# A change to a kernel

A Trainium2 kernel in raw Bass. Each change is traced through the code before it is run; then its result is given, and at the end why.

## The inputs

From the reference program:

~~~python
kernel_name = 'mk_flamingo_gated_d4_seqx_r8_118cc3'
~~~

The reference program's inputs, by name, type and shape:

~~~text
x: float32 [32, 64, 128]
ctx_768: float32 [32, 64, 96]
g_xattn: float32 [4]
g_ffn: float32 [4]
L0_xattn_W_d2v: float32 [128, 96]
L0_xattn_b_d2v: float32 [128]
L0_xattn_W_img: float32 [128, 128]
L0_xattn_b_img: float32 [128]
L0_xattn_W_txt: float32 [128, 128]
L0_xattn_b_txt: float32 [128]
L0_xattn_W_att0: float32 [64, 128]
L0_xattn_b_att0: float32 [64]
L0_xattn_W_att1: float32 [64, 128]
L0_xattn_b_att1: float32 [64]
L0_xattn_W_f1: float32 [512, 256]
L0_xattn_b_f1: float32 [512]
L0_xattn_W_f2: float32 [128, 512]
L0_xattn_b_f2: float32 [128]
L0_ffn_w_gate: float32 [384, 128]
L0_ffn_w_up: float32 [384, 128]
L0_ffn_w_down: float32 [128, 384]
L1_xattn_W_Q: float32 [128, 128]
L1_xattn_W_K: float32 [96, 128]
L1_xattn_W_V: float32 [96, 128]
L1_xattn_W_O: float32 [128, 128]
L1_xattn_ln_lat_g: float32 [128]
L1_xattn_ln_lat_b: float32 [128]
L1_xattn_ln_in_g: float32 [96]
L1_xattn_ln_in_b: float32 [96]
L1_ffn_switch_w: float32 [128, 8]
L1_ffn_switch_b: float32 [8]
L1_ffn_w1: float32 [8, 128, 512]
L1_ffn_b1: float32 [8, 512]
L1_ffn_w2: float32 [8, 512, 128]
L1_ffn_b2: float32 [8, 128]
L2_xattn_Wq: float32 [128, 128]
L2_xattn_bq: float32 [128]
L2_xattn_Wk: float32 [96, 128]
L2_xattn_bk: float32 [128]
L2_xattn_Wv: float32 [96, 128]
L2_xattn_bv: float32 [128]
L2_xattn_Wo: float32 [128, 128]
L2_xattn_bo: float32 [128]
L2_ffn_ln1_g: float32 [128]
L2_ffn_ln1_b: float32 [128]
L2_ffn_attn_w: float32 [128, 128]
L2_ffn_ln2_g: float32 [128]
L2_ffn_ln2_b: float32 [128]
L2_ffn_gate_w: float32 [8, 128]
L2_ffn_gate_proj: float32 [8, 512, 128]
L2_ffn_up_proj: float32 [8, 512, 128]
L2_ffn_down_proj: float32 [8, 128, 512]
L3_xattn_Wq: float32 [128, 1024]
L3_xattn_Wk: float32 [96, 1024]
L3_xattn_Wv: float32 [96, 1024]
L3_xattn_Wo: float32 [1024, 128]
L3_xattn_bo: float32 [128]
L3_ffn_gate_w: float32 [128, 8]
L3_ffn_gate_b: float32 [8]
L3_ffn_w1: float32 [8, 128, 512]
L3_ffn_b1: float32 [8, 512]
L3_ffn_w2: float32 [8, 512, 128]
L3_ffn_b2: float32 [8, 128]
~~~

## The kernel

This version passes the check below. Parts that the changes do not touch are left out, as marked.

~~~python
from contextlib import ExitStack
import numpy as np
import concourse.bass as bass
from concourse import mybir
F32 = mybir.dt.float32
BF16 = mybir.dt.bfloat16
I32 = mybir.dt.int32
U32 = mybir.dt.uint32
ALU = mybir.AluOpType
ACT = mybir.ActivationFunctionType
AX = mybir.AxisListType
RED = bass.bass_isa.ReduceOp
P = 128
B, S, D, C = 32, 64, 128, 96
T = B * S
NT = T // P
NG = B // 4
GT = 4 * S
CH = 512
NC = T // CH
E = 8
F = 512
NF = F // P
I0 = 384
NI = I0 // P
BLK = 32
EPS = 1e-5
TABLE = 14080
ARENA = TABLE + 3 * E * F
MAGIC = 1.5 * 2.0 ** 23
TOPK = {1: 1, 2: 2, 3: 2}
NQ = {l: -(-(TOPK[l] * NT + E - 1) // 4) * 4 for l in TOPK}
QB = {l: sum(NQ[m] for m in TOPK if m < l) for l in TOPK}
HMM = {1: 1, 2: 2, 3: 1}
HB = {l: sum(NQ[m] * HMM[m] for m in TOPK if m < l) for l in TOPK}
KB = {l: sum(TOPK[m] for m in TOPK if m < l) for l in TOPK}
GB = {l: NG * (l - 1) for l in TOPK}
UB = {l: 4 * GB[l] for l in TOPK}
WE = {1: 2 * F + D + NF, 2: 3 * F, 3: 2 * F + D + NF}
UNITS = 4
LAYERS = 4
class Own:
    def __init__(self, eng, sem, default):
        self.eng, self.sem, self.default = eng, sem, default
        self.base, self.n, self.pending = {}, {}, []
    def __call__(self, ins, name=None, by=1):
        name = name or self.default
        ins.then_inc(self.sem(name), by)
        self.add(name, by)
        return ins
    def add(self, name, by):
        self.n[name] = self.n.get(name, 0) + by
        if name not in self.pending:
            self.pending.append(name)
    def wait(self):
        for name in self.pending:
            self.eng.wait_ge(self.sem(name), self.base.get(name, 0) + self.n[name])
        self.pending = []
    def enter(self, i, steps):
        self.outer, self.steps = dict(self.n), steps
        for name, k in steps.items():
            self.base[name] = self.n.get(name, 0) + i * k
            self.n[name] = 0
    def leave(self, turns):
        for name, k in self.steps.items():
            assert self.n[name] == k, (name, self.n[name], k)
            self.n[name] = self.outer.get(name, 0) + turns * k
        self.base, self.pending = {}, list(self.steps)
def flamingo_kernel(nc, a, out, last=8):
    ctx = ExitStack()
    with ctx:
        def sb(name, shape, dt=F32):
            return ctx.enter_context(nc.sbuf_tensor(name, shape, dt))
        sems = {}
        def sem(name):
            if name not in sems:
                sems[name] = ctx.enter_context(nc.semaphore(name))
            return sems[name]
        ps = ctx.enter_context(nc.psum_tensor("ps", [P, 8, CH], F32))
        ident = sb("ident", [P, P])
        identb = sb("identb", [P, P], BF16)
        ones = sb("ones", [1, P])
        headmask = {1: sb("headmask1", [P, 2]), 2: sb("headmask2", [P, 4])}
        gates = sb("gates", [P, 8])
        invcount = sb("invcount", [P, 7])
        before = sb("before", [P, P], BF16)
        onesb = sb("onesb", [P, P], BF16)
        zero = sb("zero", [P, D])
        tile_i = sb("tile_i", [1, max(NQ.values())], I32)
        tile_f = sb("tile_f", [1, max(NQ.values())])
        rank = sb("rank", [P, E])
        x = sb("x", [P, NT, D])
        xh = sb("xh", [P, NT, D])
        xnT = sb("xnT", [P, T])
        ctxT = sb("ctxT", [C, T])
        ctxnT = sb("ctxnT", [C, T])
        bst = sb("bst", [P, NT, 6])
        mv = sb("mv", [P, NT, 2])
        st1 = sb("st1", [P, NT])
        st2 = sb("st2", [P, NT])
        rstd = sb("rstd", [P, NT])
        rstd2 = sb("rstd2", [P, NT])
        arena = sb("arena", [P, ARENA])
        def view(lo, n, p=P):
            return arena[0:p, lo:lo + n]
        W0 = [("d2v", 0, 96), ("img", 96, 128), ("txt", 224, 128), ("att0", 352, 128), ("att1", 480, 128),
              ("f1", 608, 1024), ("f2", 1632, 512)]
        COUNT0 = [P * C, P * P, P * P, P * P, P * P, 512 * 256, 512 * P]
        w0 = sb("w0", [P, 2144])
        q0 = sb("q0", [P, 2144], BF16)
        q0T = sb("q0T", [P, 17, P], BF16)
        wsum = sb("wsum", [P, 7])
        wtot = sb("wtot", [P, 7])
        wscale = sb("wscale", [P, 7])
        whalf = sb("whalf", [P, 7])
        wnhalf = sb("wnhalf", [P, 7])
        bias0 = sb("bias0", [P, 9])
        batt = sb("batt", [P, 2, P])
        bf2 = sb("bf2", [P, P])
        amax = sb("amax", [P, 16])
        amaxp = sb("amaxp", [P, 1])
        amaxg = sb("amaxg", [P, 1])
        iscale = sb("iscale", [P, 1])
        irecip = sb("irecip", [P, 1])
        oscale = sb("oscale", [P, 4])
        wff = sb("wff", [P, 9, P])
        wffs = sb("wffs", [P, 36])
        wffr = sb("wffr", [P, 36])
        wffT = sb("wffT", [P, 9, P])
        WIN = {1: P, 2: P, 3: 1024}
        HEADS = {1: 8, 2: 16, 3: 16}
        wq = {l: sb(f"wq{l}", [P, WIN[l]]) for l in (1, 2, 3)}
        wk = {l: sb(f"wk{l}", [C, WIN[l]]) for l in (1, 2, 3)}
        wv = {l: sb(f"wv{l}", [C, WIN[l]]) for l in (1, 2, 3)}
        wo = {1: sb("wo1", [P, 1, P]), 2: sb("wo2", [P, 1, P]), 3: sb("wo3", [P, 8, P])}
        bqk = sb("bqk", [P, 2])
        rows = sb("rows", [1, 3, P])
        lng = sb("lng", [P, 8])
        gw = {1: sb("gw1", [P, E]), 2: sb("gw2", [P, E]), 3: sb("gw3", [P, E])}
        gwn = sb("gwn", [E, P])
        gb = sb("gb", [1, 2, E])
        attw = sb("attw", [P, P])
        attwT = sb("attwT", [P, P])
        lg = sb("lg", [P, NT, E])
        oh1 = sb("oh1", [P, NT, E])
        oh2 = sb("oh2", [P, NT, E])
        ohb = sb("ohb", [P, NT * E], BF16)
        tmpe = sb("tmpe", [P, NT, E])
        tiles_a = sb("tiles_a", [P, 2 * E])
        tiles_b = sb("tiles_b", [P, 2 * E])
        firstrow = sb("firstrow", [P, E])
        rowf = sb("rowf", [P, NT])
        row = sb("row", [P, 2, NT], U32)
        reached = sb("reached", [1, max(NQ.values()), E])
        expert_f = sb("expert_f", [1, max(NQ.values())])
        expert_of = sb("expert_of", [1, max(NQ.values())], I32)
        v1 = sb("v1", [P, NT])
        v2 = sb("v2", [P, NT])
        v3 = sb("v3", [P, NT])
        sorted_x = nc.dram_tensor("sorted_x", (max(NQ.values()) * P, D), F32, kind="Internal").ap()
        sorted_y = nc.dram_tensor("sorted_y", (max(NQ.values()) * P, D), F32, kind="Internal").ap()
        loads = {}
        N_PAR = {}
        block = ctx.enter_context(nc.Block())
        def table(l):
            return view(TABLE, E * WE[l]).rearrange("p (e n) -> p e n", e=E)
        hT = view(0, 1024).rearrange("p (u f t) -> p u f t", u=2, f=NF)
        sg = view(1024, 1024).rearrange("p (u t) -> p u t", u=2)
        xq = view(2048, 512).rearrange("p (s d) -> p s d", s=4)
        xqT = view(2560, 256).rearrange("p (u t) -> p u t", u=2)
        wst = view(2816, 4 * 3 * F).rearrange("p (s n) -> p s n", s=4)
        yall = view(8960, max(NQ.values()) * D).rearrange("p (q d) -> p q d", d=D)
        ytok = view(8960, 2 * NT * D).rearrange("p (k j d) -> p k j d", k=2, d=D)
        hres = view(0, 2048).rearrange("p (j d) -> p j d", d=D)
        @block.sync
        def _(sp):
            def load(dst, src, s):
                loads[s.name] = loads.get(s.name, 0) + 1
                sp.dma_start(dst, src, allow_slow_non_contiguous=True).then_inc(s, 16)
            xr = a["x"].rearrange("b s d -> (b s) d").rearrange("(j p) d -> p j d", p=P)
            cr = a["ctx_768"].rearrange("b s d -> (b s) d").rearrange("(j p) d -> p j d", p=P)
            load(x[:, :, :], xr, sem("loaded_x"))
            load(view(0, NT * C).rearrange("p (j d) -> p j d", d=C), cr, sem("loaded_ctx"))
            w = sem("loaded_w0")
            load(w0[:, 0:96], a["L0_xattn_W_d2v"], w)
            load(w0[:, 96:224], a["L0_xattn_W_img"], w)
            load(w0[:, 224:352], a["L0_xattn_W_txt"], w)
            for i, nm in enumerate(("L0_xattn_W_att0", "L0_xattn_W_att1")):
                for h in range(2):
                    load(w0[64 * h:64 * h + 64, 352 + 128 * i:480 + 128 * i], a[nm], w)
            load(w0[:, 608:1632].rearrange("p (c n) -> p c n", c=4),
                 a["L0_xattn_W_f1"].rearrange("(c p) n -> p c n", p=P), w)
            load(w0[:, 1632:2144], a["L0_xattn_W_f2"], w)
            def col(v):
                return v.rearrange("(p o) -> p o", o=1)
            for i, nm in enumerate(("b_d2v", "b_img", "b_txt")):
                load(bias0[:, i:i + 1], col(a["L0_xattn_" + nm]), w)
            for i, nm in enumerate(("L0_xattn_b_att0", "L0_xattn_b_att1")):
                for h in range(2):
                    load(bias0[64 * h:64 * h + 64, 3 + i:4 + i], col(a[nm]), w)
                    load(batt[:, i, 64 * h:64 * h + 64], a[nm].rearrange("(o n) -> o n", o=1).partition_broadcast(P), w)
            load(bias0[:, 5:9], a["L0_xattn_b_f1"].rearrange("(f p) -> p f", p=P), w)
            load(bf2[:, :], a["L0_xattn_b_f2"].rearrange("(o n) -> o n", o=1).partition_broadcast(P), w)
            load(gates[:, 0:4], a["g_xattn"].rearrange("(o n) -> o n", o=1).partition_broadcast(P), w)
            load(gates[:, 4:8], a["g_ffn"].rearrange("(o n) -> o n", o=1).partition_broadcast(P), w)
            for i, nm in enumerate(("w_gate", "w_up")):
                load(wff[:, 3 * i:3 * i + 3, :], a["L0_ffn_" + nm].rearrange("(c p) n -> p c n", p=P), sem("loaded_wff"))
            load(wff[:, 6:9, :], a["L0_ffn_w_down"].rearrange("p (c n) -> p c n", c=3), sem("loaded_wff"))
            r = sem("loaded_rest")
# ... lines 210 to 239 left out
            for l in (1, 2, 3):
                if last < 2 * l + 2:
                    continue
                t, par = table(l), sem("loaded_experts")
# ... lines 244 to 263 left out
                def load_tile(i, s_):
                    rows_ = sorted_x[bass.ds((4 * i + s_) * P, P), :] if not isinstance(i, int) else \
                        sorted_x[(4 * i + s_) * P:(4 * i + s_ + 1) * P, :]
                    sp.dma_start(xq[:, s_, :], rows_).then_inc(sem(f"xq_loaded{s_}"), 16)
                def store_tiles(i):
                    sp.wait_ge(sem("y_taken"), QB[l] + 4 * i + 6)
                    if isinstance(i, int):
                        dst, src = sorted_y[4 * i * P:4 * (i + 1) * P, :], yall[:, 4 * i:4 * i + 4, :]
                    else:
                        dst, src = sorted_y[bass.ds(i * 4 * P, 4 * P), :], yall[:, bass.ds(4 * i, 4), :]
                    sp.dma_start(dst.rearrange("(q p) d -> p q d", p=P), src).then_inc(sem("y_stored"), 16)
# ... lines 275 to 315 left out
        NSUB = {1: 2, 2: 4}
# ... lines 317 to 344 left out
        SCALE = {0: 128.0 ** -0.5, 1: 0.25, 2: 8.0 ** -0.5, 3: 0.125}
        CLAMP = 10000.0 / SCALE[2]
        SQRTS = {"one": 1, "two": 2, "both": 2}
        norms = []
        plan = [("one", "ctx"), ("one", "x")]
        if last >= 2: plan += [("one", "x")]
        if last >= 3: plan += [("two", "x")]
        if last >= 4: plan += [("one", "x")]
        if last >= 5: plan += [("one", "x")]
        if last >= 6: plan += [("both", "x"), ("one", "h")]
        if last >= 7: plan += [("one", "x")]
        if last >= 8: plan += [("one", "x")]
        sq_before = [sum(SQRTS[k] for k, _ in plan[:i]) for i in range(len(plan) + 1)]
        @block.gpsimd
        def _(g):
# ... lines 360 to 377 left out
            own.wait()
            own(g.tensor_copy(identb[:, :], ident[:, :]), "constants")
            def sum_rows():
                g.wait_ge(sem("wsum_ready"), 1)
                g.partition_all_reduce(wtot[:, :], wsum[:, :], P, RED.add).then_inc(sem("wtot_ready"), 1)
            sum_rows()
            n_max = 6 + (5 if last >= 2 else 0)
            for k in range(n_max):
                g.wait_ge(sem("amaxp_ready"), k + 1)
                g.partition_all_reduce(amaxg[:, :], amaxp[:, :], P, RED.max).then_inc(sem("amaxg_ready"), 1)
            for l in (1, 2, 3):
                if last < 2 * l + 1:
                    continue
                src = ctxnT if l == 1 else ctxT
# ... lines 392 to 395 left out
                with g.Fori(0, NG) as i:
                    g.wait_ge(sem(f"v_mm_{l}"), 4 * i + 4 if l == 3 else i + 1)
                    g.tensor_copy(ctxs[:, :], src[:, bass.ds(i * GT, GT)]).then_inc(sem("ctx_staged"), 1)
                if last < 2 * l + 2:
                    continue
                if l == 1:
# ... lines 402 to 413 left out
        def _(v):
            own = Own(v, sem, "vec_own")
            k_norm = [0]
            k_max = [0]
            def normalise(src, width, kind, outs, then=None):
# ... lines 419 to 423 left out
                own.wait()
                k = sq_before[k_norm[0]]
                v.tensor_scalar(st1[:, :], mv[:, :, 1], EPS, None, ALU.add).then_inc(sem("var_ready"), 1)
                v.wait_ge(sem("sd_ready"), k + 1)
                own(v.reciprocal(rstd[:, :], st2[:, :]))
                own.wait()
                last_r = rstd
                if kind != "one":
# ... lines 432 to 435 left out
                    v.tensor_scalar(st1[:, :], rstd2[:, :], EPS, None, ALU.add).then_inc(sem("var_ready"), 1)
                    v.wait_ge(sem("sd_ready"), k + 2)
                    own(v.reciprocal(rstd2[:, :], st2[:, :]))
                    own.wait()
# ... lines 440 to 442 left out
                for j in range(NT):
# ... lines 444 to 446 left out
                    v.tensor_scalar(outs[0][:, j, :], src[:, j, :], mv[:, j, 0:1], last_r[:, j:j + 1],
                                    ALU.subtract, ALU.mult).then_inc(sem("norm_ready"), 1)
                k_norm[0] += 1
            def scale_from(parts, floor, levels):
                own.wait()
                v.tensor_reduce(amaxp[:, :], parts, AX.X, ALU.max, apply_absolute_value=True).then_inc(sem("amaxp_ready"), 1)
                k_max[0] += 1
                v.wait_ge(sem("amaxg_ready"), k_max[0])
                if floor == 1e-8:
                    own(v.tensor_scalar(iscale[:, :], amaxg[:, :], floor, 1.0 / levels, ALU.max, ALU.mult))
                else:
                    own(v.tensor_scalar(iscale[:, :], amaxg[:, :], 1.0 / levels, floor, ALU.mult, ALU.max))
                own.wait()
                own(v.reciprocal(irecip[:, :], iscale[:, :]))
                own.wait()
            def quantise(dst, src, scratch):
                own(v.tensor_scalar(scratch, src, irecip[:, 0:1], MAGIC, ALU.mult, ALU.add))
                own.wait()
                own(v.tensor_scalar(dst, scratch, MAGIC, None, ALU.subtract))
            def out_scale(i, w):
                own(v.tensor_tensor(oscale[:, i:i + 1], iscale[:, :], wscale[:, w:w + 1], ALU.mult))
# ... lines 468 to 527 left out
            def chunk_maxima(buf, name, base=0, n=NC):
                for c in range(n):
                    v.wait_ge(sem(name), base + c + 1)
                    own(v.tensor_reduce(amax[:, c:c + 1], buf(c), AX.X, ALU.max, apply_absolute_value=True))
# ... lines 532 to 609 left out
            def add_tiles(name, scalar, banks=(0, 1), base=0):
                for c in range(NC):
                    v.wait_ge(sem(name), c + 1)
                    own(v.scalar_tensor_tensor(x[:, 4 * c:4 * c + 4, :],
                                               ps[:, banks[c % 2], :].rearrange("p (j d) -> p j d", d=D), scalar,
                                               x[:, 4 * c:4 * c + 4, :], ALU.mult, ALU.add), name + "_used")
                own.wait()
            add_tiles("f2_mm", oscale[:, 2:3])
            def finish():
                own.wait()
                v.sem_inc(sem("x_final"), 1)
            if last == 1:
                return finish()
            normalise(x, D, "one", [xh])
# ... lines 624 to 627 left out
            def requantise(buf, name=None):
                own(v.tensor_scalar(buf, buf, irecip[:, 0:1], MAGIC, ALU.mult, ALU.add))
                own.wait()
                own(v.tensor_scalar(buf, buf, MAGIC, iscale[:, 0:1], ALU.subtract, ALU.mult), name)
# ... lines 632 to 667 left out
            add_tiles("down_mm", gates[:, 4:5])
            if last == 2:
                return finish()
            def attention(l):
# ... lines 672 to 692 left out
                def weigh(i, u):
                    n = 2 * sub
                    p_ = t["p"][:, u, 0:w].rearrange("p (n s) -> p n s", s=S)
                    v.wait_ge(sem("s_exp"), UNITS * i + (UB[l] + u + 1))
                    own(v.tensor_reduce(t["sum"][:, u, 0:n], p_, AX.X, ALU.add))
                    own.wait()
                    own(v.reciprocal(t["rec"][:, u, 0:n], t["sum"][:, u, 0:n]))
                    own.wait()
                    v.tensor_tensor(p_, p_, t["rec"][:, u, 0:n].unsqueeze(2).to_broadcast([P, n, S]),
                                    ALU.mult).then_inc(sem("prob"), 1)
# ... lines 703 to 715 left out
                def outputs(i, quartet):
                    v.wait_ge(sem(f"av_mm_{l}"), 2 * i + (quartet + 1))
                    o_ = t["o"].rearrange("p (k h c s) -> p k h c s", k=8, h=2, c=2)
                    for hh in range(2):
                        own(v.tensor_copy(o_[:, 4 * quartet:4 * quartet + 4, hh, 1, :],
                                          ps[:, 5, :].rearrange("p (k h s) -> p k h s", k=4, h=2)[:, :, hh, :]),
                            f"o_half_{l}")
# ... lines 723 to 757 left out
            def one_hot(dst, val, vmax):
                bc = lambda q: q[:, :].unsqueeze(2).to_broadcast([P, NT, E])
                own(v.tensor_reduce(vmax[:, :], val[:, :, :], AX.X, ALU.max))
                own.wait()
                own(v.tensor_tensor(dst[:, :, :], val[:, :, :], bc(vmax), ALU.is_equal))
                own.wait()
                own(v.tensor_tensor(dst[:, :, :], dst[:, :, :], rank[:, :].unsqueeze(1).to_broadcast([P, NT, E]), ALU.mult))
                own.wait()
                own(v.tensor_reduce(v3[:, :], dst[:, :, :], AX.X, ALU.max))
                own.wait()
                own(v.tensor_tensor(dst[:, :, :], dst[:, :, :], bc(v3), ALU.is_equal))
                own.wait()
# ... lines 770 to 834 left out
                def stage(i, s_):
                    e = v.value_load(expert_of[0:1, 4 * i + s_:4 * i + s_ + 1] if isinstance(i, int) else
                                     expert_of[0:1, bass.ds(4 * i + s_, 1)], min_val=0, max_val=E - 1)
                    if not (isinstance(i, int) and 4 * i + s_ < 4):
                        v.wait_ge(sem("y_mm"), 4 * i + (QB[l] + s_ - 3))
                        v.wait_ge(sem("y_taken"), 4 * i + (QB[l] + s_ - 1))
                    v.tensor_copy(wst[:, s_ % 4, 0:WE[l]].unsqueeze(1), table(l)[:, bass.ds(e, 1), :]
                                  ).then_inc(sem("w_staged"), 1)
                def take_output(i, s_):
                    v.wait_ge(sem("y_mm"), 4 * i + (QB[l] + s_ + 1))
                    y = yall[:, 4 * i + s_, :] if isinstance(i, int) else \
                        yall[:, bass.ds(4 * i + s_, 1), :].rearrange("p o d -> p (o d)")
                    src = ps[:, 4 + s_ % 2, 0:P]
                    if l == 2:
                        ins = v.tensor_copy(y, src)
                    else:
                        ins = v.tensor_tensor(y, src, wst[:, s_ % 4, 2 * F:2 * F + D], ALU.add)
                    ins.then_inc(sem("y_taken"), 1)
                def turn(i, first=False, final=False):
                    for s_ in range(4):
                        if not (final and s_ >= 2):
                            stage(i, s_ + 2)
                        if l == 2:
                            v.wait_ge(sem("h_mm"), 8 * i + (HB[l] + 2 * s_ + 2))
                            v.wait_ge(sem("silu_ready"), 4 * i + (s_ + 1))
                            v.tensor_tensor(hT[:, s_ % 2, :, :].rearrange("p f t -> p (f t)"), sg[:, s_ % 2, :], ps[:, 2 + s_ % 2, :], ALU.mult
                                            ).then_inc(sem("gated_ready"), 1)
                        if not (first and s_ == 0):
                            take_output(i, s_ - 1)
# ... lines 864 to 883 left out
            for l in (1, 2, 3):
                normalise(x, D, "two" if l == 1 else "one", [xh])
                v.sem_inc(sem("att_open"), 1)
                attention(l)
                if last == 2 * l + 1:
                    return finish()
                if l != 2:
# ... lines 891 to 901 left out
                experts(l)
                if last == 2 * l + 2:
                    return finish()
        @block.scalar
        def _(s):
            own = Own(s, sem, "act_own")
            k_norm = [0]
            m_tr = [0]
            def deviations(kind="one"):
                for _ in range(SQRTS[kind]):
                    k_norm[0] += 1
                    s.wait_ge(sem("var_ready"), k_norm[0])
                    s.activation(st2[:, :], st1[:, :], ACT.Sqrt).then_inc(sem("sd_ready"), 1)
            def to_feature(dst, w=P, g=None, b=None):
                m = m_tr[0]
                for c in range(NC):
                    s.wait_ge(sem("norm_T"), NC * m + c + 1)
                    o, i_ = dst[0:w, CH * c:CH * c + CH], ps[0:w, c % 2, :]
                    if g is None:
                        ins = s.copy(o, i_)
                    else:
                        ins = s.activation(o, i_, ACT.Identity, bias=b, scale=g)
                    ins.then_inc(sem("norm_feature"), 1)
                m_tr[0] += 1
            s.wait_ge(sem("loaded_w0"), 16 * N_W0)
            s.activation(gates[:, :], gates[:, :], ACT.Tanh).then_inc(sem("gates_ready"), 1)
            for n in range(3):
# ... lines 929 to 931 left out
                if n == 0:
                    own(s.copy(q0T[0:C, 0, :], src[0:C, 0, :]))
                    s.copy(q0T[:, 1:8, :], src[:, 1:8, :]).then_inc(sem("q0T_ready"), 1)
                else:
                    s.copy(q0T[:, 8 * n:8 * n + k, :], src[:, 0:k, :]).then_inc(sem("q0T_ready"), 1)
            for n in range(3):
                k = min(4, 9 - 4 * n)
# ... lines 939 to 947 left out
            def linear(base, name, dst, sc, bi, banks=4):
                for c in range(NC):
                    s.wait_ge(sem("lin0"), base + c + 1)
                    s.activation(dst[:, CH * c:CH * c + CH], ps[:, 4 + c, :], ACT.Identity, bias=bias0[:, bi:bi + 1],
                                 scale=oscale[:, sc:sc + 1]).then_inc(sem(name), 1)
# ... lines 953 to 981 left out
            for n in range(NF * NC):
                f, c = n // NC, n % NC
                s.wait_ge(sem("f1_mm"), n + 1)
                s.activation(h0[:, f, CH * c:CH * c + CH], ps[:, n % 4, :], ACT.Relu, bias=bias0[:, 5 + f:6 + f],
                             scale=oscale[:, 1:2]).then_inc(sem("h0_ready"), 1)
            if last == 1:
                return
            deviations()
            to_feature(xnT)
            for w, buf in ((0, gate0), (1, up0)):
                for n in range(NI * NC):
# ... lines 993 to 995 left out
                    if w == 1 and c == NC - 1:
                        s.wait_ge(sem("gu_quant"), f + 1)
                        s.activation(sig0[:, f, :], gate0[:, f, :], ACT.Sigmoid).then_inc(sem("sig_ready"), 1)
            if last == 2:
                return
            def attention(l):
# ... lines 1002 to 1004 left out
                def expo(i, u):
                    s.wait_ge(sem(f"s_sub_{l}"), UNITS * i + (u + 3))
                    p_ = t["p"][:, u, 0:w]
                    s.activation(p_, p_, ACT.Exp, scale=SCALE[l]).then_inc(sem("s_exp"), 1)
                def probT(i, u):
                    s.wait_ge(sem("pT_mm"), UNITS * i + (UB[l] + u + 1))
                    s.copy(t["pt"][:, u % 2, 0:sub, :], ps[:, 2 + u % 2, 0:sub * P].rearrange("p (h n) -> p h n", n=P)
                           ).then_inc(sem("pT_ready"), 1)
# ... lines 1013 to 1039 left out
                def outputs(i, quartet):
                    s.wait_ge(sem(f"av_mm_{l}"), 2 * i + (quartet + 1))
                    o_ = t["o"].rearrange("p (k h c s) -> p k h c s", k=8, h=2, c=2)
                    for hh in range(2):
                        s.copy(o_[:, 4 * quartet:4 * quartet + 4, hh, 0, :],
                               ps[:, 4, :].rearrange("p (k h s) -> p k h s", k=4, h=2)[:, :, hh, :]
                               ).then_inc(sem(f"o_other_{l}"), 1)
                def narrow(i, u):
                    if l == 3:
                        return
                    s.wait_ge(sem(f"av_mm_{l}"), UNITS * i + (u + 1))
                    for c in range(2):
                        ins = s.copy(t["o"][32 * u:32 * u + 32, 0:GT].rearrange("p (h c s) -> p h c s", h=2, c=2)[:, :, c, :],
                                     ps[32 * c:32 * c + 32, 4 + u % 2, 0:P].rearrange("p (h s) -> p h s", h=2))
                    ins.then_inc(sem(f"o_other_{l}"), 1)
# ... lines 1055 to 1098 left out
                def operand(i, s_):
                    s.wait_ge(sem("xq_T"), 4 * i + (QB[l] + s_ + 1))
                    o, src = xqT[:, s_ % 2, :], ps[:, 6 + s_ % 2, 0:P]
                    if l == 2:
                        ins = s.activation(o, src, ACT.Identity, bias=lng[:, 7:8], scale=lng[:, 6:7])
                    else:
                        ins = s.copy(o, src)
                    ins.then_inc(sem("xqT_ready"), 1)
                def hidden(i, s_):
                    if l == 2:
                        s.wait_ge(sem("h_mm"), 8 * i + (HB[l] + 2 * s_ + 1))
                        s.activation(sg[:, s_ % 2, :], ps[:, s_ % 2, :], ACT.Silu).then_inc(sem("silu_ready"), 1)
                        return
                    b1 = wst[:, s_ % 4, 2 * F + D:2 * F + D + NF]
                    s.wait_ge(sem("h_mm"), 4 * i + (HB[l] + s_ + 1))
                    for f in range(NF):
                        s.activation(hT[:, s_ % 2, f, :], ps[:, s_ % 2, P * f:P * f + P], fn, bias=b1[:, f:f + 1]
                                     ).then_inc(sem("hidden_ready"), 1)
                operand(0, 0)
                turns = NQ[l] // 4
                def turn(i, final=False):
                    for s_ in range(4):
                        if not (final and s_ == 3):
                            operand(i, s_ + 1)
                        hidden(i, s_)
# ... lines 1124 to 1126 left out
            for l in (1, 2, 3):
# ... lines 1128 to 1132 left out
                attention(l)
                if last == 2 * l + 1:
                    return
                if l == 2:
# ... lines 1137 to 1147 left out
                experts(l)
                if last == 2 * l + 2:
                    return
        @block.tensor
        def _(t_):
            pe = t_
            m_tr = [0]
            k_norm = [0]
            def tiles_T(src, w, wait, feature):
                m = m_tr[0]
                for c in range(NC):
                    if c >= 2:
                        pe.wait_ge(sem("norm_feature"), feature + c - 1)
                    for k in range(4):
                        j = 4 * c + k
                        if wait:
                            pe.wait_ge(sem("norm_ready"), NT * k_norm[0] + j + 1)
                        ins = pe.transpose(ps[0:w, c % 2, P * k:P * k + P], src[:, j, :], ident[:, :])
                    ins.then_inc(sem("norm_T"), 1)
                m_tr[0] += 1
                if wait:
                    k_norm[0] += 1
            pe.wait_ge(sem("constants"), 1)
            pe.wait_ge(sem("q0_ready"), 1)
            for n in range(17):
                src = q0[:, 0:96] if n == 0 else q0[:, 96 + 128 * (n - 1):96 + 128 * n]
                o = ps[0:src.shape[1], n // 8, :].bitcast(BF16)[:, P * (n % 8):P * (n % 8) + P]
                ins = pe.transpose(o, src, identb[:, :])
                if n % 8 == 7 or n == 16:
                    ins.then_inc(sem("q0_T"), 1)
            pe.wait_ge(sem("wff_ready"), 1)
            for n in range(9):
                ins = pe.transpose(ps[:, 3 + n // 4, P * (n % 4):P * (n % 4) + P], wff[:, n, :], ident[:, :])
                if n % 4 == 3 or n == 8:
                    ins.then_inc(sem("wff_T"), 1)
            pe.wait_ge(sem("loaded_ctx"), 16)
            pe.wait_ge(sem("q0T_ready"), 3)
            tiles_T(ctok, C, False, 0)
            def bf_tiles_T(src, w, name):
                for j in range(NT):
                    o = ps[0:w, 2 + j // 8, :].bitcast(BF16)[:, P * (j % 8):P * (j % 8) + P]
                    ins = pe.transpose(o, src[:, j, :], identb[:, :])
                    if j % 8 == 7:
                        ins.then_inc(sem(name), 1)
            pe.wait_ge(sem("qctx_ready"), 1)
            bf_tiles_T(qctx, C, "qctx_T")
            pe.wait_ge(sem("qctxT_ready"), 2)
            pe.wait_ge(sem("wffT_ready"), 3)
            for c in range(NC):
                pe.matmul(ps[:, 4 + c, :], q0T[0:C, 0, :], qT[0:C, CH * c:CH * c + CH], start=True, stop=True
                          ).then_inc(sem("lin0"), 1)
            pe.wait_ge(sem("norm_feature"), NC)
            for c in range(NC):
                if c >= 2:
                    pe.wait_ge(sem("norm_feature"), NC + 2 * (c - 1))
                for k in range(4):
                    j = 4 * c + k
                    pe.wait_ge(sem("norm_ready"), j + 1)
                    ins = pe.transpose(ps[0:C, c % 2, P * k:P * k + P], xh[:, j, 0:C], ident[:, :])
                ins.then_inc(sem("norm_T"), 1)
            m_tr[0] = 2
            k_norm[0] = 2
            pe.wait_ge(sem("qtok_ready"), 1)
            bf_tiles_T(qtok, D, "qtok_T")
            pe.wait_ge(sem("qtokT_ready"), 2)
            pe.wait_ge(sem("act0_ready"), NC)
            for c in range(NC):
                pe.matmul(ps[:, 4 + c, :], q0T[:, 2, :], qT[:, CH * c:CH * c + CH], start=True, stop=True
                          ).then_inc(sem("lin0"), 1)
            pe.wait_ge(sem("fused0_ready"), NC)
            pe.wait_ge(sem("qT_ready"), 1)
            for c in range(NC):
                pe.matmul(ps[:, 4 + c, :], q0T[:, 1, :], qT[:, CH * c:CH * c + CH], start=True, stop=True
                          ).then_inc(sem("lin0"), 1)
            pe.wait_ge(sem("act0_ready"), 3 * NC)
            pe.wait_ge(sem("qT_ready"), 2)
            for r in range(2):
                for c in range(NC):
                    if r:
                        pe.wait_ge(sem("kT_ready"), c + 1)
                    pe.matmul(ps[:, c, :], q0T[:, 3 + r, :], qT[:, CH * c:CH * c + CH], start=True, stop=True
                              ).then_inc(sem("lin0"), 1)
                for c in range(NC):
                    if r:
                        pe.wait_ge(sem("ktok_ready"), c + 1)
                    for k in range(4):
                        j = 4 * c + k
                        ins = pe.matmul(ps[:, 4 + c, P * k:P * k + P], qT[:, P * j:P * j + P], q0T[:, 3 + r, :],
                                        start=True, stop=True)
                    ins.then_inc(sem("ktok_mm"), 1)
            pe.wait_ge(sem("kT_ready"), 2 * NC)
            pe.wait_ge(sem("ktok_ready"), 2 * NC)
            for r in range(2):
                if r:
                    pe.wait_ge(sem("fused_ready"), 4)
                for g in range(NG):
                    for c in range(2):
                        for hh in range(2):
                            b = 4 * g + 2 * hh + c
                            n = 2 * (g % 4) + c
                            ins = pe.matmul(ps[64 * hh:64 * hh + 64, g // 4, S * n:S * n + S],
                                            fused[:, S * b:S * b + S], kT[r][:, S * b:S * b + S], start=True, stop=True)
                    if g % 4 == 3:
                        ins.then_inc(sem("s0_mm"), 1)
                for u in range(2):
                    pe.wait_ge(sem("s0_prob"), 2 * r + u + 1)
                    for g in range(4):
                        ins = pe.transpose(ps[:, 2 + u, P * g:P * g + P], prob[:, 512 * u + P * g:512 * u + P * g + P],
                                           ident[:, :])
                    ins.then_inc(sem("pT0_mm"), 1)
                for u in range(2):
                    pe.wait_ge(sem("probT0_ready"), 2 * r + u + 1)
                    for c in range(2):
                        for g in range(4):
                            for hh in range(2):
                                j = 2 * (4 * u + g) + hh
                                n = 2 * g + hh
                                ins = pe.matmul(ps[:, 4 + 2 * u + c, S * n:S * n + S],
                                                ktok[r][64 * c:64 * c + 64, j, :],
                                                probT[64 * c:64 * c + 64, 4 * u + g, 64 * hh:64 * hh + 64],
                                                start=True, stop=True)
                        ins.then_inc(sem("av0_mm"), 1)
            pe.wait_ge(sem("qT_ready"), 3)
            for n in range(NF * NC):
                f, c = n // NC, n % NC
                if n >= 4:
                    pe.wait_ge(sem("h0_ready"), n - 3)
                pe.matmul(ps[:, n % 4, :], q0T[:, 5 + 2 * f, :], qT[:, CH * c:CH * c + CH], start=True, stop=False)
                pe.matmul(ps[:, n % 4, :], q0T[:, 6 + 2 * f, :],
                          qavg[:, 8 * c:8 * c + 8].unsqueeze(2).to_broadcast([P, 8, S]),
                          start=False, stop=True).then_inc(sem("f1_mm"), 1)
            def token_products(name, n, lhsT, rhs):
                for c in range(NC):
                    if c >= 2:
                        pe.wait_ge(sem(name + "_used"), c - 1)
                    for k in range(4):
                        j = 4 * c + k
                        for f in range(n):
                            ins = pe.matmul(ps[:, c % 2, P * k:P * k + P], lhsT(f, j), rhs(f), start=(f == 0),
                                            stop=(f == n - 1))
                    ins.then_inc(sem(name), 1)
            pe.wait_ge(sem("qh_ready"), NF)
            pe.wait_ge(sem("h0_ready"), NF * NC)
            token_products("f2_mm", NF, lambda f, j: qh[:, f, P * j:P * j + P], lambda f: q0T[:, 13 + f, :])
            if last == 1:
                return
            pe.wait_ge(sem("xq_ready"), 1)
            feature = [3 * NC]
            def norm_T():
                tiles_T(xh, D, True, feature[0])
                feature[0] += NC
                pe.wait_ge(sem("norm_feature"), feature[0])
            norm_T()
            for w in range(2):
                for n in range(NI * NC):
                    f, c = n // NC, n % NC
                    if n + w >= 4 or w:
                        pe.wait_ge(sem("gu_ready"), NI * NC * w + n - 3)
                    pe.matmul(ps[:, n % 4, :], wffT[:, 3 * w + f, :], xnT[:, CH * c:CH * c + CH], start=True, stop=True
                              ).then_inc(sem("gu_mm"), 1)
            pe.wait_ge(sem("o_ready"), 1)
            token_products("down_mm", NI, lambda f, j: gate0[:, f, P * j:P * j + P], lambda f: wffT[:, 6 + f, :])
            if last == 2:
                return
            def attention(l):
                t = att(l)
                d = WIN[l] // HEADS[l]
                sub = 4 if l != 1 else 2
                nkk = {1: 2, 2: 4, 3: 4}[l]
                def apart():
                    pe.sem_inc(sem("waited"), 1)
                def at_group(src, i):
                    return src[:, i * GT:i * GT + GT] if isinstance(i, int) else src[:, bass.ds(i * GT, GT)]
                def queries_keys(i):
                    xg = at_group(xnT, i)
                    cg = at_group(ctxnT if l == 1 else ctxT, i)
                    if l != 3:
                        if not (isinstance(i, int) and i == 0):
                            pe.wait_ge(sem(f"x_added_{l}"), i)
                        pe.matmul(ps[:, 6, 0:GT], wq[l][:, :], xg, start=True, stop=True).then_inc(sem(f"q_mm_{l}"), 1)
                        pe.matmul(ps[:, 7, 0:GT], wk[l][:, :], cg, start=True, stop=True).then_inc(sem(f"k_mm_{l}"), 1)
                        return
                    for j in range(4):
                        if j >= 2:
                            pe.wait_ge(sem(f"q_ready_{l}"), 4 * i + (j - 1))
                        for k in range(2):
                            n = 2 * j + k
                            ins = pe.matmul(ps[:, 6 + j % 2, GT * k:GT * k + GT], wq[l][:, P * n:P * n + P], xg,
                                            start=True, stop=True)
                        ins.then_inc(sem(f"q_mm_{l}"), 1)
                    for j in range(4):
                        if j < 2:
                            pe.wait_ge(sem(f"q_ready_{l}"), 4 * i + (j + 3))
                        else:
                            pe.wait_ge(sem(f"k_ready_{l}"), 4 * i + (j - 1))
                        for k in range(2):
                            n = 2 * j + k
                            ins = pe.matmul(ps[:, 6 + j % 2, GT * k:GT * k + GT], wk[l][:, P * n:P * n + P], cg,
                                            start=True, stop=True)
                        ins.then_inc(sem(f"k_mm_{l}"), 1)
                def value_rows(i):
                    pe.wait_ge(sem("ctx_staged"), i + (GB[l] + 1))
                    if l != 3:
                        for hh in range(2):
                            o = ps[:, 7, P * hh:P * hh + P]
                            ins = pe.matmul(o, ctxs[:, P * hh:P * hh + P], wv[l][:, :], start=True, stop=(l == 1))
                            if l == 2:
                                ins = pe.matmul(o, ones[:, :], rows[:, 0, :], start=False, stop=True)
                        ins.then_inc(sem(f"v_mm_{l}"), 1)
                        return
                    for j in range(4):
                        if j == 1:
                            pe.wait_ge(sem(f"x_added_{l}"), i + 1)
                        elif j > 1:
                            pe.wait_ge(sem(f"v_ready_{l}"), 4 * i + (j - 1))
                        hh, half = j // 2, j % 2
                        pe.matmul(ps[:, 7 - j % 2, :], ctxs[:, P * hh:P * hh + P], wv[l][:, 512 * half:512 * half + 512],
                                  start=True, stop=True).then_inc(sem(f"v_mm_{l}"), 1)
                def scores(i, u):
                    pe.wait_ge(sem(f"s_sub_{l}"), UNITS * i + (u + 1))
                    if u == 0:
                        pe.wait_ge(sem(f"q_ready_{l}"), (4 if l == 3 else 1) * (i + 1))
                        pe.wait_ge(sem(f"k_ready_{l}"), nkk * (i + 1))
                    apart()
                    for c in range(2):
                        for hh in range(2):
                            lo = S * (2 * hh + c)
                            if l != 3:
                                r = 32 * u
                                o = ps[64 * hh:64 * hh + 64, u % 2, 0:2 * sub * S]
                                ins = pe.matmul(o.rearrange("p (h c s) -> p h c s", c=2, s=S)[:, :, c, :], t["q"][r:r + 32, 0, lo:lo + S],
                                                t["k"][r:r + 32, :, lo:lo + S], start=True, stop=True)
                            else:
                                r = 64 * (u % 2)
                                for k in range(4):
                                    ch = 4 * (u // 2) + k
                                    ins = pe.matmul(ps[64 * hh:64 * hh + 64, u % 2, S * (2 * k + c):S * (2 * k + c) + S],
                                                    t["q"][r:r + 64, ch, lo:lo + S], t["k"][r:r + 64, ch, lo:lo + S],
                                                    start=True, stop=True)
                    ins.then_inc(sem("s_mm"), 1)
                def turn(i, u):
                    pe.wait_ge(sem("prob"), UNITS * i + (UB[l] + u + 1))
                    for k in range(sub):
                        ins = pe.transpose(ps[:, 2 + u % 2, P * k:P * k + P], t["p"][:, u, P * k:P * k + P], ident[:, :])
                    ins.then_inc(sem("pT_mm"), 1)
                def values(i, u):
                    pe.wait_ge(sem("pT_ready"), UNITS * i + (UB[l] + u + 1))
                    if l != 3:
                        pe.wait_ge(sem(f"o_other_{l}"), UNITS * i + (u + 1))
                        for hh in range(2):
                            for k in range(sub):
                                ins = pe.matmul(ps[0:64, 4 + u % 2, S * hh:S * hh + S],
                                                t["v"][:, 4 * hh + u, 64 * k:64 * k + 64],
                                                t["pt"][:, u % 2, k, S * hh:S * hh + S], start=(k == 0), stop=(k == sub - 1))
                        ins.then_inc(sem(f"av_mm_{l}"), 1)
                        return
                    apart()
                    for c in range(2):
                        r = 64 * c
                        for hh in range(2):
                            for k in range(sub):
                                pt = t["pt"][r:r + 64, u % 2, k, 64 * hh:64 * hh + 64]
                                h = 2 * (4 * (u // 2) + k) + u % 2
                                q = 64 * (u % 2)
                                o = ps[q:q + 64, 4 + c, P * k + S * hh:P * k + S * hh + S]
                                ins = pe.matmul(o, t["v"][r:r + 64, hh, d * h:d * h + d], pt, start=True, stop=True)
                    if u % 2:
                        ins.then_inc(sem(f"av_mm_{l}"), 1)
                def project_out(i):
                    if l != 3:
                        pe.wait_ge(sem(f"o_other_{l}"), UNITS * i + 6)
                    else:
                        pe.wait_ge(sem(f"o_half_{l}"), 4 * i + 4)
                        pe.wait_ge(sem(f"o_other_{l}"), 4 * i + 4)
                    for hh in range(2):
                        o = ps[:, 6, P * hh:P * hh + P]
                        n = WIN[l] // P
                        for k in range(n):
                            lt = t["o"][:, P * hh:P * hh + P] if l != 3 else \
                                t["o"].rearrange("p (k n) -> p k n", k=8)[:, k, P * hh:P * hh + P]
                            ins = pe.matmul(o, lt, wo[l][:, k, :], start=(k == 0), stop=(l == 1 and k == n - 1))
                        if l > 1:
                            ins = pe.matmul(o, ones[:, :], rows[:, l - 1, :], start=False, stop=True)
                    ins.then_inc(sem("att_mm"), 1)
                def group(i, more):
                    value_rows(i)
                    scores(i, 2)
                    turn(i, 1)
                    pe.wait_ge(sem(f"v_ready_{l}"), 4 * i + 4 if l == 3 else i + 1)
                    values(i, 0)
                    scores(i, 3)
                    turn(i, 2)
                    values(i, 1)
                    if more:
                        queries_keys(i + 1)
                        scores(i + 1, 0)
                    turn(i, 3)
                    if l == 3:
                        pe.wait_ge(sem(f"o_half_{l}"), 4 * i + 2)
                        pe.wait_ge(sem(f"o_other_{l}"), 4 * i + 2)
                    values(i, 2)
                    if more:
                        scores(i + 1, 1)
                    values(i, 3)
                    if more:
                        turn(i + 1, 0)
                    project_out(i)
                pe.nop().then_inc(sem(f"v_mm_{l}"), 4 if l == 3 else 1)
                queries_keys(0)
                scores(0, 0)
                scores(0, 1)
                turn(0, 0)
                with pe.Fori(0, NG - 1) as i:
                    group(i, True)
                group(NG - 1, False)
            def experts(l):
                for j in range(NT):
                    o = ps[:, 7, E * j:E * j + E]
                    ins = pe.matmul(o, xnT[:, P * j:P * j + P], gw[l][:, :], start=True, stop=(l == 2))
                    if l != 2:
                        ins = pe.matmul(o, ones[:, :], gb[:, l // 2, :], start=False, stop=True)
                ins.then_inc(sem("logits"), 1)
                pe.wait_ge(sem("choice_ready"), l)
                w = NT * E
                pe.matmul(ps[:, 6, 0:w], before[:, :], ohb[:, :], start=True, stop=False)
                for j in range(1, NT):
                    pe.matmul(ps[:, 6, E * j:w], onesb[:, :], ohb[:, 0:w - E * j], start=False, stop=(j == NT - 1))
                for j in range(NT):
                    ins = pe.matmul(ps[:, 5, 0:E], onesb[:, :], ohb[:, E * j:E * j + E], start=(j == 0), stop=(j == NT - 1))
                ins.then_inc(sem("places_mm"), 1)
                if l == 2:
                    t = table(l)
                    pe.wait_ge(sem("loaded_experts"), 16 * N_PAR[l])
                    for n in range(3 * E):
                        if n >= 4:
                            pe.wait_ge(sem("wexpT_ready"), n - 3)
                        for f in range(NF):
                            lo = F * (n % 3) + P * f
                            ins = pe.transpose(ps[:, n % 4, P * f:P * f + P], t[:, n // 3, lo:lo + P], ident[:, :])
                        ins.then_inc(sem("wexp_T"), 1)
                    pe.wait_ge(sem("wexpT_ready"), 3 * E)
                def load_T(i, s_):
                    pe.wait_ge(sem(f"xq_loaded{s_ % 4}"), 16 * (i + (QB[l] // 4 + s_ // 4 + 1)))
                    pe.transpose(ps[:, 6 + s_ % 2, 0:P], xq[:, s_ % 4, :], ident[:, :]).then_inc(sem("xq_T"), 1)
                def hidden(i, s_):
                    pe.wait_ge(sem("xqT_ready"), 4 * i + (QB[l] + s_ + 1))
                    pe.wait_ge(sem("w_staged"), 4 * i + (QB[l] + s_ + 1))
                    for m in range(2 if l == 2 else 1):
                        for f in range(NF):
                            lo = F * m + P * f
                            ins = pe.matmul(ps[:, 2 * m + s_ % 2, P * f:P * f + P], wst[:, s_ % 4, lo:lo + P],
                                            xqT[:, s_ % 2, :], start=True, stop=True)
                        ins.then_inc(sem("h_mm"), 1)
                def output(i, s_):
                    pe.wait_ge(sem("y_taken"), 4 * i + (QB[l] + s_ + 1))
                    if l == 2:
                        pe.wait_ge(sem("gated_ready"), 4 * i + (s_ + 1))
                    else:
                        pe.wait_ge(sem("hidden_ready"), 16 * i + (4 * s_ + 4 + (0 if l == 1 else 4 * NQ[1])))
                    lo = 2 * F if l == 2 else F
                    for f in range(NF):
                        ins = pe.matmul(ps[:, 4 + s_ % 2, 0:P], hT[:, s_ % 2, f, :], wst[:, s_ % 4, lo + P * f:lo + P * f + P],
                                        start=(f == 0), stop=(f == NF - 1))
                    ins.then_inc(sem("y_mm"), 1)
                def turn(i, first=False, final=False):
                    for s_ in range(4):
                        if not (final and s_ == 3):
                            load_T(i, s_ + 1)
                        hidden(i, s_)
                        if not (first and s_ == 0):
                            output(i, s_ - 1)
                load_T(0, 0)
                turn(0, first=True)
                turns = NQ[l] // 4
                with pe.Fori(1, turns - 1) as i:
                    turn(i)
                turn(turns - 1, final=True)
                output(turns - 1, 3)
            for l in (1, 2, 3):
                norm_T()
                attention(l)
                if last == 2 * l + 1:
                    return
                norm_T()
                if l == 2:
                    pe.transpose(ps[:, 7, 0:P], attw[:, :], ident[:, :])
                    pe.transpose(ps[:, 7, P:P + E], gwn[:, :], ident[0:E, 0:E]).then_inc(sem("prep2_T"), 1)
                    pe.wait_ge(sem("prep2_ready"), 1)
                    for c in range(NC):
                        if c >= 2:
                            pe.wait_ge(sem("hres_ready"), c - 1)
                        for k in range(4):
                            j = 4 * c + k
                            ins = pe.matmul(ps[:, 4 + c % 2, P * k:P * k + P], xnT[:, P * j:P * j + P], attwT[:, :],
                                            start=True, stop=True)
                        ins.then_inc(sem("attw_mm"), 1)
                    norm_T()
                experts(l)
                if last == 2 * l + 2:
                    return
_OUTS = [((B, S, D), "float32")]
def kernel(**inputs):
    import numpy as _np
    import concourse.bacc as _bacc
    from concourse import mybir as _mybir
    from concourse.bass_utils import run_bass_kernel_spmd as _run
    nc = _bacc.Bacc("TRN2", target_bir_lowering=False, num_devices=1)
    arrays, args = {}, {}
    for name, value in inputs.items():
        arr = _np.ascontiguousarray(value)
        arrays[f"in_{name}"] = arr
        args[name] = nc.dram_tensor(f"in_{name}", arr.shape, _mybir.dt.from_np(arr.dtype), kind="ExternalInput").ap()
    shape, dtype = _OUTS[0]
    out = nc.dram_tensor("out_0", shape, _mybir.dt.from_np(_np.dtype(dtype)), kind="ExternalOutput").ap()
    flamingo_kernel(nc, args, out)
    r = _run(nc, [arrays], core_ids=[0])
    return r.results[0]["out_0"]
~~~

## The check

Each version is built for the chip and then run in the instruction-level simulator with its race detector on. The run must end, and the outputs must be finite and agree with the reference within bounds. A version can fail by a data race, a semaphore race, a deadlock, NaN or inf, wrong values, a read of memory that it has not written, or a refusal by the build. The simulator fills memory that was never written with NaN and refuses most reads of bytes that still belong to an earlier tile.

## Change 1, to the kernel above

~~~diff
--- before.py
+++ after.py
@@ -66,7 +66,7 @@
             assert self.n[name] == k, (name, self.n[name], k)
             self.n[name] = self.outer.get(name, 0) + turns * k
         self.base, self.pending = {}, list(self.steps)
-def flamingo_kernel(nc, a, out, last=8):
+def flamingo_kernel(nc, a, out, last=2 * LAYERS):
     ctx = ExitStack()
     with ctx:
         def sb(name, shape, dt=F32):
@@ -1293,6 +1293,10 @@
                 return
             pe.wait_ge(sem("xq_ready"), 1)
             feature = [3 * NC]
+            def warm(n):
+                pe.wait_ge(sem("sd_ready"), sq_before[k_norm[0]] + 1)
+                for _ in range(n):
+                    pe.matmul(ps[:, 3, :], identb[:, :], q0T[:, 0:4, :].rearrange("p a b -> p (a b)"), start=True, stop=True)
             def norm_T():
                 tiles_T(xh, D, True, feature[0])
                 feature[0] += NC
@@ -1524,6 +1528,7 @@
                 turn(turns - 1, final=True)
                 output(turns - 1, 3)
             for l in (1, 2, 3):
+                warm(12)
                 norm_T()
                 attention(l)
                 if last == 2 * l + 1:
~~~

### Trace

1. The diff, hunk by hunk.
 - The default `last=8` becomes `last=2 * LAYERS`.
 - A helper `warm(n)` is added on the tensor queue. It waits on `sd_ready`, then issues n matmuls into `ps[:, 3, :]`, with `identb[:, :]` stationary and `q0T[:, 0:4, :]` moving.
 - `warm(12)` is placed before the first `norm_T()` of each l in (1, 2, 3).

2. The default: `LAYERS = 4`, so `last` is still 8, and `kernel` calls `flamingo_kernel(nc, args, out)` without `last`. No branch changes.

3. Can the new wait be met? Its target is `sq_before[k_norm[0]] + 1`. With `last` 8 the plan kinds are one, one, one, two, one, one, both, one, one, one. The prefix sums are 0, 1, 2, 3, 5, 6, 7, 9, 10, 11, 12.
 - The code sets `k_norm[0] = 2`, and the layer 0 `norm_T()` makes it 3. At l=1 the target is 3 + 1 = 4, the first root of the "two" norm.
 - l=1 runs `norm_T()` twice, giving 5, so at l=2 the target is 6 + 1 = 7.
 - l=2 runs it three times, giving 8, so at l=3 the target is 10 + 1 = 11.
 
 Each target is reached by `s.activation(st2[:, :], st1[:, :], ACT.Sqrt).then_inc(sem("sd_ready"), 1)`, which follows `var_ready` from the vector queue.

4. Could that wait close a cycle? The vector queue does `v.wait_ge(sem("sd_ready"), k + 1)` before it issues the `norm_ready` increments, and `norm_T` already waits for `norm_ready`. The tensor queue therefore waits for an earlier event in a chain it already needed. The printed root needs no tensor work from after `warm`. Only the scalar queue is shown incrementing `sd_ready`, and it counts upwards. Part of normalise and the scalar lines 1128 to 1132 are left out, but no printed line opens a cycle.

5. Is bank 3 free at each call?
 - l=1: gate and up products used `ps[:, n % 4, :]`. The tensor queue then waited for `o_ready` and issued `down_mm` into banks 0 and 1. Some readers of bank 3 are in left-out lines, but the root comes after `add_tiles("down_mm", gates[:, 4:5])`, inside the next normalise.
 - l=2: probability transposes last used bank 3. The copy increments `pT_ready`, which `values` waits for. Experts of l=1 put hidden in banks 0 and 1.
 - l=3: the odd s_ of l=2 used bank 3 through `2 * m + s_ % 2`. Its reader increments `gated_ready`, which `output` waits for before the final `y_mm`.
 
 Later transposes into bank 3 are on the same tensor queue, whose writes land in issue order by the Trainium skill's PSUM page. No conflict is found.

6. Is the operand shape legal? Stationary is [128, 128] bf16. Moving is 4 × 128 = 512 bf16 columns on 128 partitions. Output is 512 fp32, or 2048 bytes: one bank. The Trainium skill's tensor page allows a 128×512 moving operand, so the shape closes.

7. Who wrote every byte of the moving operand? `identb` is a full copy of `ident`, ordered by `constants`. For `q0T`, the waits reach `q0T_ready` 3. The writes are `own(s.copy(q0T[0:C, 0, :], src[0:C, 0, :]))`, then `s.copy(q0T[:, 1:8, :], src[:, 1:8, :])` and the two later groups. With `C = 96`, slot 0 receives partitions 0 to 95 only. Slots 1, 2 and 3 are full.

8. Does anything fill partitions 96 to 127 of slot 0? The source transpose is `src = q0[:, 0:96]` into `ps[0:src.shape[1], ...]`, again 96 partitions. The old use is `q0T[0:C, 0, :]` for both operands' rows, which stops at 96. `q0T` has its own `sb("q0T", [P, 17, P], BF16)`, outside the arena, so no other buffer's data lies there. No printed line initialises those rows. Some constant set-up lines are left out, and none can be assumed to cover them.

9. Consequence: the first matmul of `warm(12)` at l=1 reads `q0T[96:128, 0, :]`, which is 32 partitions × 128 bf16 never written. The identity's zeros do not hide them: the moving operand is streamed whole, and 0 times the NaN fill is NaN, so columns 0 to 127 of bank 3 become NaN on all partitions. That bank's next use overwrites it with a transpose, so the final output would not show it. The read itself remains, on every schedule.

10. Weighing: semaphore targets, bank order and operand shape close on printed lines. The one fault is certain by program text: a read of unwritten SBUF at the first warm matmul, ahead of any NaN reaching an output. NaN along the way is the next most likely label. The forecast is failure by the unwritten read; a pass would need an unseen fill of those rows, or a check that overlooks them.

Verdict before the run: it reads memory that it has not written, or goes out of bounds (chance of passing: 12 in 100).

### Result

The version read memory that it had not written, or went out of bounds.

~~~text
RuntimeError: Attempt to read data for sbuf tensor q0T (id: 33) accessed memory that's partially uninitialized
~~~

## Trying a fix

Steps 7 to 9 found this fault: the message's `q0T` is the moving operand of `warm`, and its partially uninitialized part is partitions 96 to 127 of slot 0. A repair can take four fully written slots; 1 to 4 come from the `q0T[:, 1:8, :]` copy, already ordered by `q0T_ready` 3.

~~~diff
--- before.py
+++ after.py
@@ -1297,5 +1297,5 @@
                 pe.wait_ge(sem("sd_ready"), sq_before[k_norm[0]] + 1)
                 for _ in range(n):
-                    pe.matmul(ps[:, 3, :], identb[:, :], q0T[:, 0:4, :].rearrange("p a b -> p (a b)"), start=True, stop=True)
+                    pe.matmul(ps[:, 3, :], identb[:, :], q0T[:, 1:5, :].rearrange("p a b -> p (a b)"), start=True, stop=True)
             def norm_T():
                 tiles_T(xh, D, True, feature[0])
~~~

Slots 1 to 4 are written on all 128 partitions, come from 128-column slices of `q0`, and still give 512 bf16 columns, so the output stays one bank. No semaphore count or space total changes. The remaining risk is a race on bank 3 that the read error hid, since some readers of that bank lie in left-out lines; the printed waits appear to order them, so a pass is likely. Chance of passing: 86 in 100.

The patched version passed the check.

The patched version passed in the simulator and was not run on a chip, so the change of operand cures the fault. The pass also bears out the wait and the use of bank 3 for that run, where the forecast had left a risk resting on left-out lines. The patch adds no order and gives up nothing: twelve matmuls of 512 columns remain at each call.

## Why change 1 failed

The rule comes from the message: a matmul's read of its moving operand may touch only bytes that have been written, whatever becomes of its result. Before the change, the printed reader of slot 0, the first `lin0` product, took `q0T[0:C, 0, :]`, the same partitions that the copy fills. That slice kept the unwritten rows out of every printed read.

On a chip the stray rows reach only columns 0 to 127 of bank 3, and the printed code reads that bank only after later transposes have rewritten those columns (two 128-column transposes already at l = 1). Only the checker therefore seems to object; chip behaviour was not run.

The trace in hindsight. The forecast before the first run was right, and steps 7 and 8 decided it. Recounted and found to hold: the prefix sums, the targets 4, 7 and 11 from `k_norm` 3, 5 and 8, the 512 columns, and the 32 × 128 unwritten elements. The result settles step 8's doubt about an unseen fill: none covered those rows in full. Steps 4 and 5 rested partly on left-out lines; the patched version keeps the wait and bank 3, so neither failed in its run. Step 9's NaN in bank 3 was not seen, since the read stopped the run first; with the repair its cause is gone.

To carry over. When a new instruction, even one whose result is thrown away, reads several slots of an existing buffer, check the partition range of each slot's write, because one slot may be filled on fewer partitions than the rest.
